# A change to a kernel

A Trainium2 kernel in raw Bass. Each change is traced through the code before it is run; then its result is given, and at the end why.

## The inputs

The reference program's inputs, by name, type and shape:

~~~text
L0_attn_x: float32 [32, 256, 128]
L0_attn_ln_w: float32 [128]
L0_attn_ln_b: float32 [128]
L0_attn_wq: float32 [16, 128, 8]
L0_attn_wk: float32 [16, 128, 8]
L0_attn_wv: float32 [16, 128, 8]
L0_attn_wo: float32 [128, 128]
L0_ffn_W: float32 [128, 128]
L0_ffn_b: float32 [128]
L0_ffn_lora_down: float32 [4, 100]
L0_ffn_lora_up: float32 [50, 4]
L0_ffn_down_aux: float32 [100, 128]
L0_ffn_up_aux: float32 [128, 50]
~~~

## The kernel

This version passes the check below. Parts that the changes do not touch are left out, as marked.

~~~python
from contextlib import ExitStack
import concourse.bass as bass
from concourse import mybir
F32 = mybir.dt.float32
BF16 = mybir.dt.bfloat16
ALU = mybir.AluOpType
ACT = mybir.ActivationFunctionType
AX = mybir.AxisListType
P = 128
BATCHES, SEQ, D = 32, 256, 128
HEADS = 16
HD = D // HEADS
NB = SEQ // P
PARTS = 3
PART_ROWS = PARTS * HD
SPLIT_ROWS = PARTS * PART_ROWS
MAX_PARTS = 2
SCORE_ROWS = SPLIT_ROWS + MAX_PARTS
GROUP = 4
GROUPS = HEADS // GROUP
HALF = HEADS // 2
HALVES = HEADS // HALF
VW = P // GROUP
SUB = VW // 2
VBLOCK = VW + SUB
PW = SEQ + P
EPS = 1e-5
SCALE = float(HD) ** -0.5
RING = 4
STEP_FROM, LOOP_FROM, LOOP_TO, STEP_TO = 2, 8, 28, 29
RANK, DDIM, UDIM = 4, 100, 50
NORMS = 3
Q_SCALE = 2.0 ** -72
RUN = 3
Q_MASK = [2.0 ** 70, 2.0 ** -5, 2.0 ** -80]
K_MASK = [0.0, -(2.0 ** -94), -(2.0 ** -19)]
K_AFTER = -(2.0 ** 56)
UNITS = 12
SCORE_BANKS = 3
SCORE_BANK = [0, 1, 2] * 4 + [0, 1, 2, 1]
def last_in_bank(h):
    g = h - 1
    while SCORE_BANK[g % HEADS] != SCORE_BANK[h]:
        g -= 1
    return g
def head(slot):
    return slot // HALF * HALF + 2 * (slot % GROUP) + slot % HALF // GROUP
class Iteration:
    def __init__(self, eng, base, u, cache):
        self.eng, self.base, self.u, self.cache = eng, base, u, cache
        self.static = isinstance(base, int)
    def runs(self, offset):
        return not self.static or 0 <= self.base + self.u + offset < BATCHES
    def follows(self, offset):
        return self.runs(offset) and (not self.static or self.base + self.u + offset > 0)
    def batch(self, offset):
        return self.base + (self.u + offset)
    def ring(self, offset):
        return ((self.base if self.static else LOOP_FROM) + self.u + offset) % RING
    def done(self, offset, per=1, extra=0):
        c = self.u + offset + 1
        if self.static:
            return per * min(max(0, self.base + c), BATCHES + extra)
        if (c, per) not in self.cache:
            self.cache[c, per] = self.eng.snap((self.base + c) * per if per > 1 else self.base + c)
        return self.cache[c, per]
    def parity(self, offset):
        return ((self.base if self.static else LOOP_FROM) + self.u + offset) % 2
def iterate(eng, first, step, last):
    first(Iteration(eng, 0, 0, {}))
    for it in range(STEP_FROM, LOOP_FROM):
        step(Iteration(eng, it, 0, {}))
    with eng.Fori(LOOP_FROM, LOOP_TO - RING + 1, RING) as base:
        cache = {}
        for u in range(RING):
            step(Iteration(eng, base, u, cache))
    for it in range(LOOP_TO, STEP_TO):
        step(Iteration(eng, it, 0, {}))
    last(Iteration(eng, 0, 0, {}))
def build(nc, x, ln_w, ln_b, wq, wk, wv, wo, w_t, bias, down_t, up_t, down_aux, up_aux_t, out):
    with ExitStack() as ctx:
        def sb(name, shape, dt=F32):
            return ctx.enter_context(nc.sbuf_tensor(name, shape, dt))
        def sem(name):
            return ctx.enter_context(nc.semaphore(name))
        def sems(name, n):
            return [sem(f"{name}{i}") for i in range(n)]
        def bank(name):
            return ctx.enter_context(nc.psum_tensor(name, [P, 512], F32))
        max_bank = [bank(f"max_bank{i}") for i in range(2)]
        score_bank = [bank(f"score_bank{i}") for i in range(SCORE_BANKS)]
        pv_bank = bank("pv_bank")
        bank6 = bank("bank6")
        bank7 = bank("bank7")
        ident = sb("ident", [P, P])
        center = sb("center", [P, P])
        ident_b = sb("ident_b", [P, P], BF16)
        mask_q, mask_k = sb("mask_q", [P, P], BF16), sb("mask_k", [P, P], BF16)
        ones_row, warm = sb("ones_row", [1, P]), sb("warm", [1, P])
        wq_s, wk_s, wv_s, wo_s = (sb(n, [P, D]) for n in ("wq_s", "wk_s", "wv_s", "wo_s"))
        wq_t, wd_s, wi_s = (sb(n, [P, D]) for n in ("wq_t", "wd_s", "wi_s"))
        wf_s = sb("wf_s", [P, D])
        w_raw = sb("w_raw", [P, D])
        lnw_s, lnb_s = sb("lnw_s", [P, 1]), sb("lnb_s", [P, 1])
        bias_row = sb("bias_row", [1, D])
        bias_s = sb("bias_s", [P, D])
        down_s, up_s = sb("down_s", [DDIM, RANK]), sb("up_s", [RANK, UDIM])
        daux_s, uaux_s = sb("daux_s", [DDIM, D]), sb("uaux_s", [UDIM, D])
        low1, low2 = sb("low1", [RANK, D]), sb("low2", [UDIM, D])
        wc_s, bias_t = sb("wc_s", [P, D]), sb("bias_t", [P, D])
        zero_rows = sb("zero_rows", [MAX_PARTS * HEADS, SEQ], BF16)
        xa = [sb(f"xa{i}", [P, NB, D]) for i in range(RING)]
        power = sb("power", [P, NORMS * NB])
        st = sb("st", [P, NORMS * NB, 6])
        mv = [sb(f"mv{i}", [P, NORMS * NB, 2]) for i in range(2)]
        ve = sb("ve", [P, NORMS * NB])
        rs = [sb(f"rs{i}", [P, NORMS * NB]) for i in range(2)]
        xhat = sb("xhat", [P, NB, D])
        yT = sb("yT", [P, SEQ])
        parts = sb("parts", [P, PARTS, 2, SEQ], BF16)
        rest = sb("rest", [P, 2, SEQ])
        v_ext = [sb(f"v_ext{i}", [P, NB, HEADS, VBLOCK]) for i in range(RING)]
        qx = [sb(f"qx{i}", [P, HEADS, SEQ], BF16) for i in range(RING)]
        kx = [sb(f"kx{i}", [P, HEADS, SEQ], BF16) for i in range(RING)]
        rowmax = [sb(f"rowmax{i}", [P, NB, HEADS]) for i in range(2)]
        mpart = sb("mpart", [P, NB, P], BF16)
        mT = sb("mT", [MAX_PARTS * HEADS, SEQ], BF16)
        max_parts = mpart[:, :, 0:MAX_PARTS * HEADS].rearrange("p n (a h) -> p n a h", a=MAX_PARTS)
        probs = sb("probs", [P, HEADS, 2 * SEQ])
        pv_s = [sb(f"pv_s{i}", [P, SEQ]) for i in range(HALVES)]
        rden = [sb(f"rden{i}", [P, NB, HALF]) for i in range(HALVES)]
        attn = sb("attn", [P, NB, D])
        attnT = sb("attnT", [P, SEQ])
        xr = sb("xr", [P, NB, D])
        z = sb("z", [P, NB, D])
        zT = sb("zT", [P, SEQ])
        f = [sb(f"f{i}", [P, NB, D]) for i in range(2)]
        y = sb("y", [P, NB, D])
        q_rows = nc.dram_tensor("q_rows", [(PART_ROWS + MAX_PARTS) * HEADS, SEQ], BF16).ap()
        k_rows = nc.dram_tensor("k_rows", [(2 * PARTS - 1) * P, SEQ], BF16).ap()
        s_w1, s_w, s_wqt = sem("first_weights_loaded"), sem("weights_loaded"), sem("wq_scaled")
        s_const = sem("constants_made")
        s_zero = sem("zero_rows_made_and_stored")
        s_vfill, s_ones, s_mask_made = sem("v_ext_filled"), sem("ones_made"), sem("mask_rows_made")
        s_slot = sems("mask_rows_of_slot", RING)
        s_pad = sem("max_parts_padded")
        s_low, s_lowc = sem("low_rank_product"), sem("low_rank_copied")
        s_xa, s_xr, s_st = sem("xa_loaded"), sem("xr_loaded"), sem("y_stored")
        s_stat, s_mv, s_ve, s_rs = sem("stats"), sem("mean_var"), sem("variance_plus_eps"), sem("rstd")
        s_mvinit, s_xhat = sem("mean_var_filled"), sem("xhat_ready")
        s_xT, s_yT = sem("xT_in_bank6"), sem("yT_ready")
        s_qk, s_p1, s_rest, s_p2, s_p3 = (sem("qk_in_bank6"), sem("parts1_ready"), sem("rest_ready"),
                                          sem("parts2_ready"), sem("parts3_ready"))
        s_q_stored, s_stored = sem("q_stored"), sem("k_stored")
        s_expand = sem("heads_expanded")
        s_v, s_vx = sem("v_in_bank6"), sem("v_ext_ready")
        s_mscore, s_mread = sems("max_scores_in_unit", UNITS), sems("row_max_of_unit", UNITS)
        s_mp1, s_mp2 = sem("max_part1"), sem("max_part2")
        s_mTp, s_mT = sem("maxT_in_bank6"), sem("maxT_ready")
        s_mrow = sem("max_rows_loaded")
        s_score, s_exp = sems("scores_in_bank_h", HEADS), sems("exp_of_h", HEADS)
        s_mask = sems("probs_masked_group", GROUPS)
        s_pv, s_pvs = sems("pv_in_bank_group", GROUPS), sems("pv_copied_half", HALVES)
        s_ot, s_rden, s_norm = sems("pvT_in_bank_half", HALVES), sems("rden_half", HALVES), sems("attn_half", HALVES)
        s_aT, s_aTs = sem("attnT_in_bank7"), sem("attnT_ready")
        s_wo, s_z = sem("out_in_bank7"), sem("z_ready")
        s_zT, s_zTs = sem("zT_in_bank"), sem("zT_ready")
        s_ff, s_f = sem("linear_in_bank7"), sem("f_ready")
        s_y = sem("y_ready")
        first_weights = [(lnw_s, ln_w), (lnb_s, ln_b), (wq_s, wq), (wk_s, wk)]
        weights = [(wv_s, wv), (wo_s, wo), (w_raw, w_t), (bias_row, bias), (down_s, down_t), (up_s, up_t),
                   (daux_s, down_aux), (uaux_s, up_aux_t)]
        N_W1, N_W = 16 * len(first_weights), 16 * len(weights)
        N_CONST = 7
        N_MASKS = 4 + 2 * RUN
        EXPAND = 16 * 2 * PARTS
        STORES = 16 * 2
        MAX_ROWS = 16 * MAX_PARTS
        s_passed = {e: sem(f"waits_passed_{e}") for e in ("sp", "pool", "dve")}
        def alone(eng, name):
            eng.sem_inc(s_passed[name], 1)
        block = ctx.enter_context(nc.Block())
        def rows(dram, batch):
            return dram[bass.ds(batch, 1), :, :].rearrange("o (n p) d -> p (o n) d", p=P)
        Z_AT, F_AT = -6, -7
        def norms(it, o):
            return not it.static or 0 <= it.base + o < BATCHES - F_AT
        def turns(it, o):
            return it.done(o, 1, -F_AT)
        def columns(it, o):
            parts = [k for k, offset in enumerate((o, o + Z_AT, o + F_AT)) if it.runs(offset)]
            return slice(NB * parts[0], NB * parts[-1] + NB)
        def first_use(it, offset):
            return it.static and 0 <= it.base + offset < RING
        @block.sync
        def _(sp):
            def load_weights():
                for tile, dram in weights:
                    sp.dma_start(tile[:, :], dram[:, :]).then_inc(s_w, 16)
            def store_zero_rows():
                sp.wait_ge(s_zero, 1)
                sp.dma_start(q_rows[PARTS * P:, :], zero_rows[:, :]).then_inc(s_zero, 16)
            def load_xa(it, o):
                sp.wait_ge(s_xhat, it.done(o - RING))
                sp.wait_ge(s_xa, it.done(o - 1, 16))
                sp.dma_start(xa[it.ring(o)][:, :, :], rows(x, it.batch(o))).then_inc(s_xa, 16)
            def load_xr(it, o):
                sp.wait_ge(s_z, it.done(o - 1))
                sp.dma_start(xr[:, :, :], rows(x, it.batch(o))).then_inc(s_xr, 16)
            def store_parts(it, o):
                sp.wait_ge(s_expand, it.done(o - 1, EXPAND))
                alone(sp, "sp")
                sp.wait_ge(s_p3, it.done(o))
                for dram, which, first, n, stored in ((q_rows, 0, 0, PARTS, s_q_stored), (k_rows, 1, 0, PARTS, s_stored),
                                                      (k_rows, 1, PARTS, PARTS - 1, s_stored)):
                    sp.dma_start(dram[first * P:(first + n) * P, :].rearrange("(i p) s -> p i s", p=P),
                                 parts[:, 0:n, which, :]).then_inc(stored, 16)
            def expand(it, o):
                if it.static:
                    sp.wait_ge(s_zero, 17)
                    if first_use(it, o):
                        sp.wait_ge(s_slot[it.base + o], 2)
                sp.wait_ge(s_score[HEADS - 1], it.done(o - RING))
                alone(sp, "sp")
                r = it.ring(o)
                q, k = (t.rearrange("(r h) s -> r h s", h=HEADS) for t in (q_rows, k_rows))
                sp.wait_ge(s_q_stored, it.done(o, 16))
                for turn in range(PARTS):
                    a, n = turn * PART_ROWS, PART_ROWS + (MAX_PARTS if turn == PARTS - 1 else 0)
                    sp.dma_start(qx[r][a:a + n, :, :], q[0:n, :, :]).then_inc(s_expand, 16)
                sp.wait_ge(s_stored, it.done(o, STORES))
                for turn in range(PARTS):
                    a = turn * PART_ROWS
                    sp.dma_start(kx[r][a:a + PART_ROWS, :, :],
                                 k[turn * HD:turn * HD + PART_ROWS, :, :]).then_inc(s_expand, 16)
            def load_max_rows(it, o):
                sp.wait_ge(s_mT, it.done(o))
                for part in range(MAX_PARTS):
                    sp.dma_start(qx[it.ring(o)][SPLIT_ROWS + part:SPLIT_ROWS + part + 1, :, :],
                                 mT[part * HEADS:(part + 1) * HEADS, :]).then_inc(s_mrow, 16)
            def store_y(it, o):
                sp.wait_ge(s_y, it.done(o))
                sp.dma_start(rows(out, it.batch(o)), y[:, :, :]).then_inc(s_st, 16)
            def first(at):
                load_xa(at, 0)
                load_weights()
                store_zero_rows()
                load_xa(at, 1)
                load_xa(at, 2)
                load_xa(at, 3)
                load_xa(at, 4)
                store_parts(at, 0)
                expand(at, 0)
                store_parts(at, 1)
                expand(at, 1)
                load_xa(at, 5)
                load_max_rows(at, 0)
                store_parts(at, 2)
            def step(it):
                if it.runs(-4):
                    load_xr(it, -4)
                if it.runs(0):
                    expand(it, 0)
                if it.follows(4):
                    load_xa(it, 4)
                if it.runs(-7):
                    store_y(it, -7)
                if it.runs(1):
                    store_parts(it, 1)
                if it.runs(-1):
                    load_max_rows(it, -1)
            def last(at):
                load_xr(at, 25)
                store_y(at, 22)
                expand(at, 29)
                load_xr(at, 26)
                load_max_rows(at, 28)
                store_parts(at, 30)
                expand(at, 30)
                store_y(at, 23)
                load_xr(at, 27)
                load_max_rows(at, 29)
                store_parts(at, 31)
                store_y(at, 24)
                expand(at, 31)
                store_y(at, 25)
                load_max_rows(at, 30)
                load_xr(at, 28)
                load_xr(at, 29)
                store_y(at, 26)
                load_max_rows(at, 31)
                load_xr(at, 30)
                store_y(at, 27)
                load_xr(at, 31)
                store_y(at, 28)
                store_y(at, 29)
                store_y(at, 30)
                store_y(at, 31)
            iterate(sp, first, step, last)
            sp.wait_ge(s_st, 16 * BATCHES)
        @block.gpsimd
        def _(pool):
            pool.memset(ident[:, :], 0.0).then_inc(s_const, 1)
            pool.memset(ident_b[:, :], 0.0).then_inc(s_const, 1)
            pool.memset(center[:, :], -1.0 / D).then_inc(s_const, 1)
            pool.memset(power[:, :], -0.5).then_inc(s_const, 1)
            pool.wait_ge(s_const, 4)
            for m, fill in ((ident, 1.0), (ident_b, 1.0), (center, 1.0 - 1.0 / D)):
                pool.affine_select(out=m[:, :], in_=m[:, :], compare_op=ALU.not_equal, fill=fill,
                                   base=0, pattern=[[-1, P]], channel_multiplier=1).then_inc(s_const, 1)
            def make_masks():
                pool.memset(mask_q[:, :], 0.0).then_inc(s_mask_made, 1)
                pool.memset(mask_k[:, :], K_AFTER).then_inc(s_mask_made, 1)
                pool.wait_ge(s_mask_made, 2)
                pool.affine_select(out=mask_k[:, :], in_=mask_k[:, :], compare_op=ALU.is_ge, fill=0.0,
                                   base=RUN * SCORE_ROWS, pattern=[[1, P]], channel_multiplier=-RUN).then_inc(s_mask_made, 1)
                for j in range(RUN):
                    pool.wait_ge(s_mask_made, 3 + 2 * j)
                    for m, fill in ((mask_q, Q_MASK[j]), (mask_k, K_MASK[j])):
                        pool.affine_select(out=m[:, :], in_=m[:, :], compare_op=ALU.not_equal, fill=fill,
                                           base=RUN * SCORE_ROWS - j, pattern=[[1, P]], channel_multiplier=-RUN)\
                            .then_inc(s_mask_made, 1)
                pool.wait_ge(s_mask_made, 3 + 2 * RUN)
                pool.affine_select(out=mask_k[:, :], in_=mask_k[:, :], compare_op=ALU.is_ge, fill=-1.0,
                                   base=-SCORE_ROWS, pattern=[[0, P]], channel_multiplier=1).then_inc(s_mask_made, 1)
            def fill_v(slot):
                pool.memset(v_ext[slot][:, :, :, :], 0.0).then_inc(s_vfill, 1)
                pool.wait_ge(s_vfill, 2 * slot + 1)
                pool.memset(v_ext[slot][:, :, :, SUB + HD:SUB + HD + 1], 1.0).then_inc(s_vfill, 1)
            def rstd(it, o):
                p = it.parity(o)
                pool.wait_ge(s_mv, turns(it, o))
                if it.static:
                    pool.wait_ge(s_f, it.done(o - 2 + Z_AT))
                    pool.wait_ge(s_y, it.done(o - 2 + F_AT))
                c = columns(it, o)
                alone(pool, "pool")
                pool.tensor_scalar(ve[:, c], mv[p][:, c, 1:2].rearrange("p n o -> p (n o)"), EPS, None, ALU.add)\
                    .then_inc(s_ve, 1)
                pool.wait_ge(s_ve, turns(it, o))
                pool.tensor_tensor(rs[p][:, c], ve[:, c], power[:, c], ALU.pow).then_inc(s_rs, 1)
            def normalize(to, source, p, first, signal):
                for n in range(NB):
                    ins = pool.tensor_scalar(to[:, n, :], source[:, n, :], mv[p][:, first + n, 0:1],
                                             rs[p][:, first + n:first + n + 1], ALU.subtract, ALU.mult)
                ins.then_inc(signal, 1)
            def normalize_x(it, o):
                pool.wait_ge(s_rs, turns(it, o))
                if it.static:
                    pool.wait_ge(s_xT, it.done(o - 1))
                alone(pool, "pool")
                normalize(xhat, xa[it.ring(o)], it.parity(o), 0, s_xhat)
            def split_maxima(it, o):
                m = rowmax[it.parity(o)]
                pool.wait_ge(s_mread[UNITS - 1], it.done(o))
                if it.static:
                    pool.wait_ge(s_pad, 1)
                    pool.wait_ge(s_mTp, it.done(o - 1))
                alone(pool, "pool")
                pool.tensor_copy(max_parts[:, :, 0, :], m[:, :, :]).then_inc(s_mp1, 1)
                pool.wait_ge(s_mp1, it.done(o))
                pool.tensor_tensor(max_parts[:, :, 1, :], m[:, :, :], max_parts[:, :, 0, :], ALU.subtract).then_inc(s_mp2, 1)
            def third_parts(it, o):
                pool.wait_ge(s_p2, it.done(o))
                pool.tensor_tensor(parts[:, 2, :, :], rest[:, :, :], parts[:, 1, :, :], ALU.subtract).then_inc(s_p3, 1)
            def mask(it, o, group):
                pool.wait_ge(s_exp[GROUP * group + GROUP - 1], it.done(o))
                alone(pool, "pool")
                t = probs[:, GROUP * group:GROUP * group + GROUP, :].rearrange("p h (c s) -> p (h c) s", s=SEQ)[:, :, 0:P]
                pool.affine_select(out=t, in_=t, compare_op=ALU.is_ge, fill=0.0, base=0,
                                   pattern=[[0, GROUP * NB], [1, P]], channel_multiplier=-1)\
                    .then_inc(s_mask[group], 1)
            def first(at):
                fill_v(0)
                rstd(at, 0)
# ... lines 376 to 421 left out
            def last(at):
                mask(at, 28, 3)
                mask(at, 29, 0)
                mask(at, 29, 1)
                split_maxima(at, 30)
                rstd(at, 33)
                mask(at, 29, 3)
                mask(at, 29, 2)
                mask(at, 30, 0)
                split_maxima(at, 31)
                mask(at, 30, 1)
                rstd(at, 34)
                mask(at, 30, 3)
                mask(at, 30, 2)
                mask(at, 31, 0)
                rstd(at, 35)
                mask(at, 31, 1)
                mask(at, 31, 2)
                mask(at, 31, 3)
                rstd(at, 36)
                rstd(at, 37)
                rstd(at, 38)
            iterate(pool, first, step, last)
        @block.scalar
        def _(act):
            def exp(it, o, h):
                act.wait_ge(s_score[h], it.done(o))
                if h % GROUP == 0 and (it.static or h in (8,)):
                    act.wait_ge(s_pv[h // GROUP], it.done(o - 1))
                act.activation(probs[:, h, 0:PW], score_bank[SCORE_BANK[h]][:, 0:PW], ACT.Exp, scale=SCALE / Q_SCALE)\
                    .then_inc(s_exp[h], 1)
            def copy_maxT(it, o):
                act.wait_ge(s_mTp, it.done(o))
                if it.static:
                    act.wait_ge(s_mrow, it.done(o - 1, MAX_ROWS))
                act.activation(mT[:, :], bank6[:, :].bitcast(BF16)[0:MAX_PARTS * HEADS, 0:SEQ], ACT.Copy)\
                    .then_inc(s_mT, 1)
            def copy_pv(it, o, half):
                act.wait_ge(s_pv[2 * half + 1], it.done(o))
                if it.static:
                    act.wait_ge(s_ot[half], it.done(o - 1))
                act.activation(pv_s[half][:, :], pv_bank[:, 0:SEQ], ACT.Copy).then_inc(s_pvs[half], 1)
            def first_parts(it, o):
                act.wait_ge(s_qk, it.done(o))
                act.wait_ge(s_q_stored, it.done(o - 1, 16))
                act.wait_ge(s_stored, it.done(o - 1, STORES))
                act.activation(parts[:, 0, :, :], bank6[:, :].rearrange("p (a s) -> p a s", a=2), ACT.Copy)\
                    .then_inc(s_p1, 1)
            def second_parts(it, o):
                act.wait_ge(s_rest, it.done(o))
                act.activation(parts[:, 1, :, :], rest[:, :, :], ACT.Copy).then_inc(s_p2, 1)
            def copy_v(it, o):
                act.wait_ge(s_v, it.done(o))
                if it.static:
                    act.wait_ge(s_vfill, 2 * min(RING, it.base + o + 1))
                    act.wait_ge(s_pv[GROUPS - 1], it.done(o - RING))
                act.activation(v_ext[it.ring(o)][:, :, :, SUB:SUB + HD],
                               bank7[:, 0:SEQ].rearrange("p (n h e) -> p n h e", n=NB, h=HEADS), ACT.Copy)\
                    .then_inc(s_vx, 1)
            def scale_yT(it, o):
                act.wait_ge(s_xT, it.done(o))
                if it.static:
                    act.wait_ge(s_w1, N_W1)
                    act.wait_ge(s_v, it.done(o - 1))
                act.activation(yT[:, :], bank6[:, 0:SEQ], ACT.Identity, bias=lnb_s[:, :], scale=lnw_s[:, :])\
                    .then_inc(s_yT, 1)
            def copy_attnT(it, o):
                act.wait_ge(s_aT, it.done(o))
                if it.static:
                    act.wait_ge(s_wo, it.done(o - 1))
                act.activation(attnT[:, :], bank7[:, 0:SEQ], ACT.Copy).then_inc(s_aTs, 1)
            def copy_zT(it, o):
                act.wait_ge(s_zT, it.done(o))
                if it.static:
                    act.wait_ge(s_ff, it.done(o - 1))
                act.activation(zT[:, :], bank6[:, 0:SEQ], ACT.Copy).then_inc(s_zTs, 1)
            def normalize_f(it, o):
                act.wait_ge(s_rs, turns(it, o - F_AT))
                act.wait_ge(s_st, it.done(o - 1, 16))
                r = rs[it.parity(o - F_AT)]
                for n in range(NB):
                    ins = act.activation(y[:, n, :], f[it.parity(o)][:, n, :], ACT.Copy,
                                         scale=r[:, 2 * NB + n:2 * NB + n + 1])
                ins.then_inc(s_y, 1)
            def fill_keys(slot):
                act.wait_ge(s_mask_made, N_MASKS)
                act.activation(kx[slot][64:P, :, :].rearrange("p h (n s) -> p (h n) s", s=P),
                               mask_k[64:P, :].rearrange("p (o s) -> p o s", o=1).to_broadcast([64, HEADS * NB, P]),
                               ACT.Copy).then_inc(s_slot[slot], 1)
            def first(at):
                scale_yT(at, 0)
                first_parts(at, 0)
# ... lines 514 to 636 left out
            def last(at):
                exp(at, 29, 11)
                exp(at, 29, 12)
                exp(at, 29, 13)
                exp(at, 29, 14)
                exp(at, 29, 15)
                exp(at, 30, 0)
                copy_attnT(at, 28)
                exp(at, 30, 1)
                exp(at, 30, 2)
                exp(at, 30, 3)
                copy_pv(at, 29, 0)
                exp(at, 30, 4)
                exp(at, 30, 5)
                exp(at, 30, 6)
                exp(at, 30, 7)
                normalize_f(at, 26)
                copy_zT(at, 28)
                exp(at, 30, 8)
                copy_pv(at, 29, 1)
                exp(at, 30, 9)
                copy_maxT(at, 31)
                exp(at, 30, 10)
                exp(at, 30, 11)
                exp(at, 30, 12)
                exp(at, 30, 13)
                exp(at, 30, 14)
                copy_pv(at, 30, 0)
                exp(at, 30, 15)
                copy_attnT(at, 29)
                exp(at, 31, 0)
                exp(at, 31, 1)
                exp(at, 31, 2)
                exp(at, 31, 3)
                exp(at, 31, 4)
                normalize_f(at, 27)
                copy_zT(at, 29)
                exp(at, 31, 5)
                exp(at, 31, 6)
                exp(at, 31, 7)
                copy_pv(at, 30, 1)
                exp(at, 31, 8)
                exp(at, 31, 9)
                exp(at, 31, 10)
                exp(at, 31, 11)
                exp(at, 31, 12)
                exp(at, 31, 13)
                normalize_f(at, 28)
                exp(at, 31, 14)
                copy_attnT(at, 30)
                exp(at, 31, 15)
                copy_pv(at, 31, 0)
                copy_pv(at, 31, 1)
                copy_zT(at, 30)
                copy_attnT(at, 31)
                normalize_f(at, 29)
                copy_zT(at, 31)
                normalize_f(at, 30)
                normalize_f(at, 31)
            for tile, dram in first_weights:
                act.dma_start(tile[:, :], dram[:, :]).then_inc(s_w1, 16)
            act.wait_ge(s_ones, 1)
            act.activation(warm[:, :], ones_row[:, :], ACT.Exp)
            iterate(act, first, step, last)
        @block.vector
        def _(dve):
            dve.memset(zero_rows[:, :], 0.0).then_inc(s_zero, 1)
            dve.memset(ones_row[:, :], 1.0).then_inc(s_ones, 1)
            dve.memset(mpart[:, :, :], 0.0).then_inc(s_pad, 1)
# ... lines 706 to 709 left out
            def low_rank(stage):
# ... lines 711 to 723 left out
                elif stage == 3:
                    dve.tensor_copy(bias_s[:, :], pv_bank[:, D:2 * D])
                    dve.tensor_copy(wc_s[:, :], pv_bank[:, 0:D]).then_inc(s_lowc, 1)
                else:
                    dve.tensor_copy(wf_s[:, :], pv_bank[:, 0:D]).then_inc(s_lowc, 1)
            def scale_wq():
                dve.wait_ge(s_w1, N_W1)
                dve.tensor_scalar(wq_t[:, :], wq_s[:, :], Q_SCALE, None, ALU.mult).then_inc(s_wqt, 1)
            def fill_queries(slot):
                dve.wait_ge(s_mask_made, N_MASKS)
                dve.tensor_copy(qx[slot][64:P, :, :].rearrange("p h (n s) -> p (h n) s", s=P),
                                mask_q[64:P, :].rearrange("p (o s) -> p o s", o=1).to_broadcast([64, HEADS * NB, P]))\
                    .then_inc(s_slot[slot], 1)
            def norm_stats(it, o):
                if it.static:
                    dve.wait_ge(s_mv, turns(it, o - 1))
                for k, (offset, loaded, per) in enumerate(((o, s_xa, 16), (o + Z_AT, s_z, 1), (o + F_AT, s_f, 1))):
                    if it.runs(offset):
                        source = (xa[it.ring(offset)], z, f[it.parity(offset)])[k]
                        dve.wait_ge(loaded, it.done(offset, per))
                        for n in range(NB):
                            ins = dve.bn_stats(st[:, k * NB + n, :], source[:, n, :])
                ins.then_inc(s_stat, 1)
            def norm_aggregate(it, o):
                dve.wait_ge(s_stat, turns(it, o))
                if it.static:
                    dve.wait_ge(s_rs, turns(it, o - 2))
                    dve.wait_ge(s_xhat, it.done(o - 2))
                    dve.wait_ge(s_y, it.done(o - 2 + F_AT))
                alone(dve, "dve")
                for k, offset in enumerate((o, o + Z_AT, o + F_AT)):
                    if it.runs(offset):
                        for n in range(NB):
                            ins = dve.bn_aggr(mv[it.parity(o)][:, k * NB + n, :], st[:, k * NB + n, :])
                ins.then_inc(s_mv, 1)
            def row_max(it, o, unit):
                quad, kind = unit // 3, unit % 3
                dve.wait_ge(s_mscore[unit], it.done(o))
                if it.static and unit == 0:
                    dve.wait_ge(s_mp2, it.done(o - 2))
                m, b = rowmax[it.parity(o)], max_bank[unit % 2]
                if kind == 0:
                    to, of = m[:, 0, quad * GROUP:quad * GROUP + GROUP], b[:, :].rearrange("p (h s) -> p h s", s=P)
                else:
                    h = quad * GROUP + 2 * (kind - 1)
                    to, of = m[:, 1, h:h + 2], b[:, :].rearrange("p (h s) -> p h s", s=SEQ)
                dve.tensor_reduce(to, of, AX.X, ALU.max).then_inc(s_mread[unit], 1)
            def second_rest(it, o):
                dve.wait_ge(s_p1, it.done(o))
                if it.static:
                    dve.wait_ge(s_p3, it.done(o - 1))
                dve.tensor_tensor(rest[:, :, :], bank6[:, :].rearrange("p (a s) -> p a s", a=2),
                                  parts[:, 0, :, :], ALU.subtract).then_inc(s_rest, 1)
            def pvT(half):
                return (bank7, bank7)[half][:, 0:SEQ].rearrange("p (n c w) -> p n c w", n=NB, c=HALF)
            def reciprocals(it, o, half):
                dve.wait_ge(s_ot[half], it.done(o))
                dve.reciprocal(rden[half][:, :, :], pvT(half)[:, :, :, HD]).then_inc(s_rden[half], 1)
            def divide(it, o, half):
                dve.wait_ge(s_rden[half], it.done(o))
                if it.static:
                    dve.wait_ge(s_aT, it.done(o - 1))
                alone(dve, "dve")
                dve.tensor_tensor(attn[:, :, half * HALF * HD:(half + 1) * HALF * HD].rearrange("p n (c e) -> p n c e", c=HALF),
                                  pvT(half)[:, :, :, 0:HD],
                                  rden[half][:, :, :].rearrange("p n (c o) -> p n c o", o=1).to_broadcast([P, NB, HALF, HD]),
                                  ALU.mult).then_inc(s_norm[half], 1)
            def residual(it, o):
                dve.wait_ge(s_wo, it.done(o))
                dve.wait_ge(s_xr, it.done(o, 16))
                if it.static:
                    dve.wait_ge(s_zT, it.done(o - 1))
                dve.scalar_tensor_tensor(out=z[:, :, :], in0=xr[:, :, :], scalar=2.0,
                                         in1=bank7[:, 0:SEQ].rearrange("p (n d) -> p n d", n=NB),
                                         op0=ALU.mult, op1=ALU.add).then_inc(s_z, 1)
            def scale_ff(it, o):
                dve.wait_ge(s_ff, it.done(o))
                dve.wait_ge(s_rs, turns(it, o - Z_AT))
                if it.static:
                    dve.wait_ge(s_y, it.done(o - 2))
                alone(dve, "dve")
                r = rs[it.parity(o - Z_AT)]
                for n in range(NB):
                    ins = dve.scalar_tensor_tensor(out=f[it.parity(o)][:, n, :], in0=bank7[:, n * D:n * D + D],
                                                   scalar=r[:, NB + n:NB + n + 1], in1=bias_s[:, :],
                                                   op0=ALU.mult, op1=ALU.add)
                ins.then_inc(s_f, 1)
            def first(at):
                norm_stats(at, 0)
                norm_aggregate(at, 0)
# ... lines 814 to 930 left out
            def last(at):
                norm_stats(at, 33)
                norm_aggregate(at, 33)
                reciprocals(at, 28, 1)
                row_max(at, 31, 0)
                row_max(at, 31, 1)
                divide(at, 28, 1)
                row_max(at, 31, 2)
                row_max(at, 31, 3)
                scale_ff(at, 27)
                row_max(at, 31, 4)
                row_max(at, 31, 5)
                row_max(at, 31, 6)
                row_max(at, 31, 7)
                residual(at, 28)
                row_max(at, 31, 8)
                row_max(at, 31, 9)
                reciprocals(at, 29, 0)
                row_max(at, 31, 10)
                row_max(at, 31, 11)
                norm_stats(at, 34)
                divide(at, 29, 0)
                reciprocals(at, 29, 1)
                norm_aggregate(at, 34)
                divide(at, 29, 1)
                scale_ff(at, 28)
                residual(at, 29)
                reciprocals(at, 30, 0)
                norm_stats(at, 35)
                divide(at, 30, 0)
                norm_aggregate(at, 35)
                reciprocals(at, 30, 1)
                divide(at, 30, 1)
                scale_ff(at, 29)
                residual(at, 30)
                norm_stats(at, 36)
                reciprocals(at, 31, 0)
                divide(at, 31, 0)
                norm_aggregate(at, 36)
                reciprocals(at, 31, 1)
                divide(at, 31, 1)
                scale_ff(at, 30)
                residual(at, 31)
                norm_stats(at, 37)
                norm_aggregate(at, 37)
                scale_ff(at, 31)
                norm_stats(at, 38)
                norm_aggregate(at, 38)
            iterate(dve, first, step, last)
        @block.tensor
        def _(pe):
            def low_rank(stage):
                if stage == 0:
                    pe.wait_ge(s_ones, 1)
                    pe.wait_ge(s_w, N_W)
                    pe.matmul(pv_bank[:, 0:D], bias_row[:, :], ones_row[:, :], start=True, stop=True)
                    ins = pe.matmul(pv_bank[0:RANK, D:2 * D], down_s[:, :], daux_s[:, :], start=True, stop=True)
                elif stage == 1:
                    pe.wait_ge(s_lowc, 1)
                    ins = pe.matmul(pv_bank[0:UDIM, 0:D], up_s[:, :], low1[:, :], start=True, stop=True)
                elif stage == 2:
                    pe.wait_ge(s_lowc, 2)
                    ins = pe.matmul(pv_bank[:, 0:D], low2[:, :], uaux_s[:, :], start=True, stop=True)
                elif stage == 3:
                    pe.wait_ge(s_lowc, 4)
                    pe.matmul(pv_bank[:, D:2 * D], bias_t[:, :], center[:, :], start=True, stop=True)
                    ins = pe.matmul(pv_bank[:, 0:D], wi_s[:, :], center[:, :], start=True, stop=True)
                else:
                    pe.wait_ge(s_lowc, 5)
                    ins = pe.matmul(pv_bank[:, 0:D], wc_s[:, :], center[:, :], start=True, stop=True)
                ins.then_inc(s_low, 1)
            def bank_free(it, *users):
                for signal, offset in users:
                    if it.runs(offset):
                        pe.wait_ge(signal, it.done(offset))
                        return
            def max_scores(it, o, unit):
                q, k = qx[it.ring(o)], kx[it.ring(o)]
                quad, kind = unit // 3, unit % 3
                if unit == 0:
                    pe.wait_ge(s_expand, it.done(o, EXPAND))
                pe.wait_ge(s_mread[(unit - 2) % UNITS], it.done(o if unit >= 2 else o - 1))
                b = max_bank[unit % 2]
                if kind == 0:
                    for g in range(GROUP):
                        h = quad * GROUP + g
                        ins = pe.matmul(b[:, g * P:g * P + P], q[:, h, 0:P], k[:, h, 0:P], start=True, stop=True)
                else:
                    for g in range(2):
                        h = quad * GROUP + 2 * (kind - 1) + g
                        pe.matmul(b[:, g * SEQ:g * SEQ + P], q[:, h, P:SEQ], k[:, h, P:SEQ], start=True, stop=True)
                        ins = pe.matmul(b[:, g * SEQ + P:g * SEQ + SEQ], q[0:SCORE_ROWS, h, P:SEQ],
                                        k[0:SCORE_ROWS, h, 0:P], start=True, stop=True)
                ins.then_inc(s_mscore[unit], 1)
            def scores(it, o, h):
                q, k, i = qx[it.ring(o)], kx[it.ring(o)], head(h)
                if h == 0:
                    pe.wait_ge(s_mrow, it.done(o, MAX_ROWS))
                last = last_in_bank(h)
                if it.static or h > 0:
                    pe.wait_ge(s_exp[last % HEADS], it.done(o if last >= 0 else o - 1))
                b = score_bank[SCORE_BANK[h]]
                pe.matmul(b[:, 0:SEQ], k[0:SCORE_ROWS, i, 0:P], q[0:SCORE_ROWS, i, :], start=True, stop=True)
                pe.matmul(b[:, SEQ:PW], k[0:SCORE_ROWS, i, P:SEQ], q[0:SCORE_ROWS, i, P:SEQ],
                          start=True, stop=True).then_inc(s_score[h], 1)
            def pv(it, o, group):
                r, sub = it.ring(o), group % 2
                pe.wait_ge(s_mask[group], it.done(o))
                if it.static:
                    if it.base + o == 0:
                        pe.wait_ge(s_lowc, 6)
                    if group == 0:
                        pe.wait_ge(s_vx, it.done(o))
                    if sub == 0:
                        pe.wait_ge(s_pvs[1 - group // 2], it.done(o - 1 + group // 2))
                window = slice(0, VW) if sub else slice(SUB, SUB + VW)
                for n in range(NB):
                    for g in range(GROUP):
                        h = GROUP * group + g
                        ins = pe.matmul(pv_bank[VW * g:VW * g + VW, n * P:SEQ], v_ext[r][:, n, head(h), window],
                                        probs[:, h, 0:SEQ] if n == 0 else probs[:, h, SEQ:PW],
                                        start=(n == 0 and sub == 0), stop=(n == NB - 1 and sub == 1),
                                        skip_group_check=True)
                ins.then_inc(s_pv[group], 1)
            def transpose2(to, source, signal):
                for n in range(NB):
                    ins = pe.transpose(to[:, n * P:n * P + P], source(n), ident[:, :])
                ins.then_inc(signal, 1)
            def linear(to, source, weight, signal):
                for n in range(NB):
                    ins = pe.matmul(to[:, n * D:n * D + D], source[:, n * P:n * P + P], weight[:, :],
                                    start=True, stop=True)
                ins.then_inc(signal, 1)
            def pv_transpose(it, o, half):
                if it.static or half in ():
                    pe.wait_ge(s_pvs[half], it.done(o))
                transpose2((bank7, bank7)[half], lambda n: pv_s[half][:, n * P:n * P + P], s_ot[half])
            def attn_transpose(it, o):
                if it.static:
                    pe.wait_ge(s_norm[0], it.done(o))
                if it.static:
                    pe.wait_ge(s_norm[1], it.done(o))
                transpose2(bank7, lambda n: attn[:, n, :], s_aT)
            def project(it, o):
                pe.wait_ge(s_aTs, it.done(o))
                linear(bank7, attnT, wo_s, s_wo)
            def z_transpose(it, o):
                if it.static:
                    pe.wait_ge(s_z, it.done(o))
                transpose2(bank6, lambda n: z[:, n, :], s_zT)
            def feed_forward(it, o):
                if it.static:
                    pe.wait_ge(s_zTs, it.done(o))
                linear(bank7, zT, wf_s, s_ff)
            def x_transpose(it, o):
                pe.wait_ge(s_xhat, it.done(o))
                transpose2(bank6, lambda n: xhat[:, n, :], s_xT)
            def queries_keys(it, o):
                if it.static:
                    pe.wait_ge(s_wqt, 1)
                if it.static:
                    pe.wait_ge(s_yT, it.done(o))
                pe.matmul(bank6[:, 0:SEQ], wq_t[:, :], yT[:, :], start=True, stop=True)
                pe.matmul(bank6[:, SEQ:2 * SEQ], wk_s[:, :], yT[:, :], start=True, stop=True).then_inc(s_qk, 1)
            def values(it, o):
                if it.static:
                    pe.wait_ge(s_w, N_W)
                    pe.wait_ge(s_yT, it.done(o))
                linear(bank7, yT, wv_s, s_v)
            def max_transpose(it, o):
                pe.wait_ge(s_mp2, it.done(o))
                for n in range(NB):
                    ins = pe.transpose(bank6[:, :].bitcast(BF16)[:, n * P:n * P + P], mpart[:, n, :], ident_b[:, :])
                ins.then_inc(s_mTp, 1)
            def first(at):
                low_rank(0)
                x_transpose(at, 0)
# ... lines 1108 to 1255 left out
            def step(it):
# ... lines 1257 to 1259 left out
                if it.runs(3):
                    if it.static:
                        bank_free(it, (s_norm[0], -1), (s_z, -2), (s_aTs, -2), (s_f, -3), (s_norm[1], -2), (s_vx, 2))
                    else:
                        pe.wait_ge(s_norm[0], it.done(-1))
                    values(it, 3)
# ... lines 1266 to 1268 left out
                if it.runs(1):
                    if it.static:
                        bank_free(it, (s_rest, 3), (s_zTs, -2), (s_yT, 3), (s_mT, 0))
                    else:
                        pe.wait_ge(s_rest, it.done(3))
                    max_transpose(it, 1)
# ... lines 1275 to 1279 left out
                if it.runs(-1):
                    if it.static:
                        bank_free(it, (s_vx, 3), (s_norm[0], -1), (s_z, -2), (s_aTs, -2), (s_f, -3), (s_norm[1], -2))
                    else:
                        pe.wait_ge(s_vx, it.done(3))
                    pv_transpose(it, -1, 1)
# ... lines 1286 to 1295 left out
                if it.runs(-2):
                    if it.static:
                        bank_free(it, (s_norm[1], -1), (s_vx, 3), (s_norm[0], -1), (s_z, -2), (s_aTs, -2), (s_f, -3))
                    else:
                        pe.wait_ge(s_norm[1], it.done(-1))
                    feed_forward(it, -2)
# ... lines 1302 to 1315 left out
                if it.runs(-1):
                    if it.static:
                        bank_free(it, (s_f, -2), (s_norm[1], -1), (s_vx, 3), (s_norm[0], -1), (s_z, -2), (s_aTs, -2))
                    else:
                        pe.wait_ge(s_f, it.done(-2))
                    attn_transpose(it, -1)
# ... lines 1322 to 1341 left out
                if it.runs(0):
                    if it.static:
                        bank_free(it, (s_z, -1), (s_aTs, -1), (s_f, -2), (s_norm[1], -1), (s_vx, 3), (s_norm[0], -1))
                    else:
                        pe.wait_ge(s_z, it.done(-1))
                    pv_transpose(it, 0, 0)
                if it.runs(-1):
                    if it.static:
                        bank_free(it, (s_yT, 4), (s_mT, 1), (s_rest, 3), (s_zTs, -2))
                    else:
                        pe.wait_ge(s_yT, it.done(4))
                    z_transpose(it, -1)
# ... lines 1354 to 1360 left out
                if it.runs(4):
                    if it.static:
                        bank_free(it, (s_zTs, -1), (s_mT, 1), (s_rest, 3))
                    else:
                        pe.wait_ge(s_zTs, it.done(-1))
                    queries_keys(it, 4)
# ... lines 1367 to 1486 left out
            pe.wait_ge(s_const, N_CONST)
            iterate(pe, first, step, last)
def kernel(**inputs):
    import numpy as np
    import concourse.bacc as bacc
    from concourse.bass_utils import run_bass_kernel_spmd
    def of(name):
        return np.asarray(inputs[name])
    def heads_inner(w):
        return w.transpose(1, 2, 0).reshape(D, D)
    arrays = {
        "x": of("L0_attn_x"),
# ... lines 1499 to 1513 left out
    args = [nc.dram_tensor(k, a.shape, mybir.dt.from_np(a.dtype), kind="ExternalInput").ap() for k, a in arrays.items()]
    out = nc.dram_tensor("out", (BATCHES, SEQ, D), F32, kind="ExternalOutput").ap()
    build(nc, *args, out)
    r = run_bass_kernel_spmd(nc, [arrays], core_ids=[0])
    return r.results[0]["out"]
~~~

## The check

Each version is built for the chip and then run in the instruction-level simulator with its race detector on. The run must end, and the outputs must be finite and agree with the reference within bounds. A version can fail by a data race, a semaphore race, a deadlock, NaN or inf, wrong values, a read of memory that it has not written, or a refusal by the build. The simulator fills memory that was never written with NaN and refuses most reads of bytes that still belong to an earlier tile.

## Change 1, to the kernel above

~~~diff
--- before.py
+++ after.py
@@ -136,8 +136,8 @@
         zT = sb("zT", [P, SEQ])
         f = [sb(f"f{i}", [P, NB, D]) for i in range(2)]
         y = sb("y", [P, NB, D])
-        q_rows = nc.dram_tensor("q_rows", [(PART_ROWS + MAX_PARTS) * HEADS, SEQ], BF16).ap()
-        k_rows = nc.dram_tensor("k_rows", [(2 * PARTS - 1) * P, SEQ], BF16).ap()
+        q_rows = [nc.dram_tensor(f"q_rows{i}", [(PART_ROWS + MAX_PARTS) * HEADS, SEQ], BF16).ap() for i in range(2)]
+        k_rows = [nc.dram_tensor(f"k_rows{i}", [(2 * PARTS - 1) * P, SEQ], BF16).ap() for i in range(2)]
         s_w1, s_w, s_wqt = sem("first_weights_loaded"), sem("weights_loaded"), sem("wq_scaled")
         s_const = sem("constants_made")
         s_zero = sem("zero_rows_made_and_stored")
@@ -199,7 +199,8 @@
                     sp.dma_start(tile[:, :], dram[:, :]).then_inc(s_w, 16)
             def store_zero_rows():
                 sp.wait_ge(s_zero, 1)
-                sp.dma_start(q_rows[PARTS * P:, :], zero_rows[:, :]).then_inc(s_zero, 16)
+                for t in q_rows:
+                    sp.dma_start(t[PARTS * P:, :], zero_rows[:, :]).then_inc(s_zero, 16)
             def load_xa(it, o):
                 sp.wait_ge(s_xhat, it.done(o - RING))
                 sp.wait_ge(s_xa, it.done(o - 1, 16))
@@ -208,22 +209,23 @@
                 sp.wait_ge(s_z, it.done(o - 1))
                 sp.dma_start(xr[:, :, :], rows(x, it.batch(o))).then_inc(s_xr, 16)
             def store_parts(it, o):
-                sp.wait_ge(s_expand, it.done(o - 1, EXPAND))
+                sp.wait_ge(s_expand, it.done(o - 2, EXPAND))
                 alone(sp, "sp")
                 sp.wait_ge(s_p3, it.done(o))
-                for dram, which, first, n, stored in ((q_rows, 0, 0, PARTS, s_q_stored), (k_rows, 1, 0, PARTS, s_stored),
-                                                      (k_rows, 1, PARTS, PARTS - 1, s_stored)):
+                q, k = q_rows[it.parity(o)], k_rows[it.parity(o)]
+                for dram, which, first, n, stored in ((q, 0, 0, PARTS, s_q_stored), (k, 1, 0, PARTS, s_stored),
+                                                      (k, 1, PARTS, PARTS - 1, s_stored)):
                     sp.dma_start(dram[first * P:(first + n) * P, :].rearrange("(i p) s -> p i s", p=P),
                                  parts[:, 0:n, which, :]).then_inc(stored, 16)
             def expand(it, o):
                 if it.static:
-                    sp.wait_ge(s_zero, 17)
+                    sp.wait_ge(s_zero, 33)
                     if first_use(it, o):
                         sp.wait_ge(s_slot[it.base + o], 2)
                 sp.wait_ge(s_score[HEADS - 1], it.done(o - RING))
                 alone(sp, "sp")
                 r = it.ring(o)
-                q, k = (t.rearrange("(r h) s -> r h s", h=HEADS) for t in (q_rows, k_rows))
+                q, k = (t.rearrange("(r h) s -> r h s", h=HEADS) for t in (q_rows[it.parity(o)], k_rows[it.parity(o)]))
                 sp.wait_ge(s_q_stored, it.done(o, 16))
                 for turn in range(PARTS):
                     a, n = turn * PART_ROWS, PART_ROWS + (MAX_PARTS if turn == PARTS - 1 else 0)
@@ -265,10 +267,10 @@
                     load_xa(it, 4)
                 if it.runs(-7):
                     store_y(it, -7)
+                if it.runs(-1):
+                    load_max_rows(it, -1)
                 if it.runs(1):
                     store_parts(it, 1)
-                if it.runs(-1):
-                    load_max_rows(it, -1)
             def last(at):
                 load_xr(at, 25)
                 store_y(at, 22)
~~~

### Trace

1. Hunks in order.
- `q_rows` and `k_rows` become lists of two DRAM tensors each.
- `store_zero_rows` stores to both copies, so `s_zero` ends at 1 + 32 = 33.
- `store_parts` waits `s_expand` for `done(o - 2, EXPAND)` instead of `o - 1`, and writes copy `it.parity(o)`.
- `expand` waits `s_zero` for 33 and reads copy `it.parity(o)`.
- In SP's `step`, `load_max_rows(it, -1)` moves ahead of `store_parts(it, 1)`.

2. Names and shapes. Each `q_rows` copy has (72/3 + 2)·16 = 26·16 = 416 rows, since PART_ROWS = 24; `t[384:, :]` is 32 rows, and `zero_rows` has MAX_PARTS·HEADS = 32. Each `k_rows` copy has 5·128 = 640 rows, covered by the two stores of 3 and 2 blocks. The last `kx` read takes r from 16 to 39 of 40, in bounds. All the new tensors are DRAM, so SBUF does not grow.

3. Do writer and reader agree on the copy inside the loop? `parity` uses `LOOP_FROM + u + offset` mod 2. LOOP_FROM is 8 and RING is 4, both even, so each trip keeps the same parity as the real batch number. At it = 9, `store_parts(it, 1)` writes copy 0 for batch 10; at it = 10, `expand(it, 0)` reads copy 0. The names match.

4. Zero rows. `s_zero` gets one from the memset, 16 from each store, and both stores follow `wait_ge(s_zero, 1)`. The value 33 needs every increment, so it is exact, and batches 0 and 1 both wait for it.

5. Store side semaphores. Can `s_q_stored` or `s_stored` mix two batches? `first_parts(o)` waits both for all of batch o-1 before it makes the parts of o, and `store_parts(o)` waits `s_p3` for o. Stores of consecutive batches are therefore never in flight together, and `wait_ge(s_q_stored, it.done(o, 16))` means what it says.

6. Does the moved `load_max_rows` make a cycle? At step it it waits for mT of it-1. That needs expand(it-1), already issued. In the printed loop `max_transpose(it, 1)` waits `s_rest` for `done(3)`: for batch it-1 this is rest of it+1, which needs stores of batch `it`, issued the step before. `queries_keys(it, 4)` comes after `max_transpose(it, 1)` in the PE step, so parts of it+2 are not asked for earlier by PE. ACT's order is left out; nothing printed shows a cycle. `last` already has `load_max_rows(28)` before `store_parts(30)`.

7. Now `s_expand`. Each expand gives six DMAs of 16, hence 96. The old wait in `store_parts(o)` was 96·o, everything issued so far. SP could not issue expand(o) until expand(o-1) had landed. Run the new `first` by hand:
- `store_parts(at, 0)`: `done(-2)` = 0.
- `expand(at, 0)`: six DMAs, total potential 96.
- `store_parts(at, 1)`: `done(-1, EXPAND)` = 96·max(0, 0) = 0, where the old value was 96. Then `s_p3` >= 2.
- `expand(at, 1)`: `s_zero` >= 33, `s_slot[1]` >= 2, `s_score[15]` >= `done(-3)` = 0, `s_q_stored` >= 32, then three DMAs; `s_stored` >= 64, then three more. Potential 192.
- `load_max_rows(at, 0)`: `s_mT` >= 1.
- `store_parts(at, 2)`: `done(0, EXPAND)` = 96.

8. Is expand(0) known to have landed when expand(1) is issued? None of SP's own waits names it. `s_p3`, `s_q_stored` and `s_stored` speak of making and storing parts of batch 1; that chain is `queries_keys(1)`, `first_parts(1)` (which waits for stores of batch 0, not for its expansion), `second_rest`, `second_parts`, `third_parts`. `s_slot[1]` comes from mask fills. No printed link of this chain reads `s_expand`.

9. Who waits on it? PE in `max_scores(0)`, unit 0: `pe.wait_ge(s_expand, it.done(o, EXPAND))` = 96. With both expansions in flight, increments of expand(1) can fill this count while a DMA of expand(0) is still missing one. Could being on one SP queue help? The Trainium skill's page on DMA says completion is not FIFO per issuing engine, and that two DMAs in flight sharing one semaphore can satisfy such a wait before the first has fully landed. The queue order does not close this count.

10. Could `load_max_rows(0)` before `store_parts(2)` close SP's wait for 96? It waits for mT of batch 0, hence for PE past its own wait for 96; but that is the ambiguous wait of step 9, and so proves nothing about expand(0).

11. What unseen order could rescue it? PE's `first` is left out. If PE passed unit 0 of `max_scores(0)` before issuing `queries_keys(1)`, then `s_p3` >= 2 would imply the wait was met by expand(0) alone. The printed lines do not decide it.

12. Middle trip, it = 10. Step 9 issued expand(9), waited for mT of 8, then `store_parts(10)` waited 96·9 = 864, which excludes expand(9). Step 10 issues expand(10) after `s_score[15]` >= 7 and stores of batch 10. `max_scores(9)` needs 960. mT of 8 proves the maxima of batch 8; it proves expand(9) only if unit 0 of batch 9 precedes `max_transpose` of batch 8 on PE. Those lines are left out. In the steady state this may hold, which would make the moved `load_max_rows` a guard there, but it does not reach back to expand(1) in `first`, which is issued before any `load_max_rows`.

13. End: expand(29), `load_max_rows(28)`, `store_parts(30)` with 96·29, expand(30): the same dependence on the unseen PE order.

14. Weighing. Copy choice, sizes, zero rows and store semaphores hold. The fault expected first is on `s_expand`: its waits for 96 can be met by increments of two expansions that nothing printed orders, from batches 0 and 1 on. A rescue would need the left out PE order in `first`. The forecast is a semaphore race.

Verdict before the run: it fails with a semaphore race (chance of passing: 19 in 100).

### Result

The version failed with a semaphore race.

~~~text
SemaphoreRace: SP (I-107) increments semaphore 133:heads_expanded from 96 to 112 and is not ordered after PE (I-3631)'s wait for it >= 96, which can be met by SP (I-89) (incremented it to 16), SP (I-90) (incremented it to 32), SP (I-91) (incremented it to 48), SP (I-93) (incremented it to 64), SP (I-94) (incremented it to 80), SP (I-95) (incremented it to 96) and also by SP (I-90) (incremented it to 32), SP (I-91) (incremented it to 48), SP (I-93) (incremented it to 64), SP (I-94) (incremented it to 80), SP (I-95) (incremented it to 96) and this update: on hardware the wait may pass after either.
~~~

## Trying a fix

Steps 7 to 9 found this: PE's wait for 96 is that of `max_scores`, I-89 to I-95 are the six DMAs of batch 0's expansion, and I-107 belongs to batch 1's. `expand` itself must now supply the order that `store_parts` gave up with `o - 2`, in every batch.

~~~diff
--- before.py
+++ after.py
@@ -223,4 +223,5 @@
                     if first_use(it, o):
                         sp.wait_ge(s_slot[it.base + o], 2)
+                sp.wait_ge(s_expand, it.done(o - 1, EXPAND))
                 sp.wait_ge(s_score[HEADS - 1], it.done(o - RING))
                 alone(sp, "sp")
~~~

All six DMAs of one expansion now land before any of the next is issued, so each later increment is ordered after those that PE or `store_parts` counted. Stores may still overlap the previous expansion, in the other copy. The wait hangs only on DMAs already issued, so it adds no cycle, and no memory. What remains is a fault behind this one: the moved `load_max_rows`, or an order in left-out lines that rested on the old, later stores. Chance of passing: 86 in 100.

The patched version passed the check.

The pass confirms that the count on `s_expand` was the only fault the check met, and that the moved `load_max_rows` makes no deadlock; no run tested that move alone, and the patched version was not run on a chip. The patch cures the fault. It gives up overlap between two expansions, which the kernel before the change did not have either. It also makes the `o - 2` wait in `store_parts` redundant: the expansion issued before it has already waited for that batch.

## Why change 1 failed

The rule is in the Trainium skill's DMA page: two DMAs in flight on one semaphore can fill a wait early, even from one issuing engine. Before the change, `sp.wait_ge(s_expand, it.done(o - 1, EXPAND))` in `store_parts` protected the count, because `expand(o)` was issued only after it.

The trace in hindsight. The forecast was right, and for the reported cause. Step 7 decided it, and steps 8 and 9 completed it by finding no other printed link and naming PE's wait. Recounted: 1 + 32 = 33, 96·9 = 864, 96·10 = 960, 26·16 = 416. Steps 6, 11, 12 and 13 left points to PE or ACT order that is not printed. The failing run settles step 11, as no such order rescued the early wait, and the pass bears out step 6. Steps 12 and 13 stay open for the failing version, since its check stopped at the wait for 96; the patched version no longer depends on that order. In the patched version `expand(at, 1)` waits for 96 while only batch 0's expansion has been issued, so `store_parts(at, 2)` comes after it has landed.

To carry over. When a second copy of a buffer lets a wait on DMA completions be relaxed, check whether that wait also kept DMAs of two batches that share one semaphore from being in flight together, and recount every other wait on that semaphore.
